# A change to a kernel

A Trainium2 kernel in raw Bass. Each change is traced through the code before it is run; then its result is given, and at the end why.

## The inputs

The reference program's inputs, by name, type and shape:

~~~text
L0_attn_x: float32 [4, 1024, 128]
L0_attn_Wqkv: float32 [128, 384]
L0_attn_Wo: float32 [128, 128]
L0_attn_conv_w: float32 [128, 7]
L0_ffn_gate_W: float32 [128, 8]
L0_ffn_W1: float32 [8, 128, 64]
L0_ffn_b1: float32 [8, 64]
L0_ffn_W2: float32 [8, 64, 128]
L0_ffn_b2: float32 [8, 128]
L0_ffn_Ws1: float32 [128, 64]
L0_ffn_bs1: float32 [64]
L0_ffn_Ws2: float32 [64, 128]
L0_ffn_bs2: float32 [128]
L0_ffn_route_scale: float32 []
~~~

## The kernel

This version passes the check below. Parts that the changes do not touch are left out, as marked.

~~~python
from contextlib import ExitStack
import numpy as np
import concourse.bass as bass
from concourse import mybir
F32 = mybir.dt.float32
BF16 = mybir.dt.bfloat16
ALU = mybir.AluOpType
ACT = mybir.ActivationFunctionType
AX_X = mybir.AxisListType.X
P = 128
HEADS = 8
HD = P // HEADS
# ... lines 13 to 16 left out
NT = T // P
HALF = 512
TPH = HALF // P
EPS = 1e-5
BIG = 3.0e38
PRE = 512
VPRE = 64
LOW = -1
TERMS = [128, 512, 256, 0, 1, 2, 4, 8, 16, 32, 64, LOW]
NM = len(TERMS)
M_LOW = TERMS.index(LOW)
M_128 = TERMS.index(128)
M_TILES = TERMS.index(512)
M_SHIFT = TERMS.index(1)
SHIFTS = TERMS[M_SHIFT:M_LOW]
NV = M_LOW
SLOTS, QUADS = 3, 4
# ... lines 34 to 40 stand in the diff
SHIFT_ROWS = 112
N_SHIFT_DMA = 16 * sum(3 if P - off > SHIFT_ROWS else 2 for off in SHIFTS)
N_PSA_FULL, N_PSA_FREE = 16, 14
PSA_V_TOK, PSA_FK_TOK, PSA_SCORES, PSA_SCORES_T, PSA_X, PSA_K, PSA_Q, PSA_V = range(8)
PSA_AHEAD = 2 * 4
N_PRODUCTS = (4, 8, 11)
N_SOFTMAX_STEPS = 11
N_FIRST_STEPS = 4
N_SUMS, N_SIDE = 4, 2
N_FRONT = 3
N_HIDDEN = 4
X3, C4, LOGITS = range(N_FRONT)
# ... lines 53 to 59 stand in the diff
    return upto(b, N_PSA_FULL, PSA_AHEAD + 2 * use + half + 1)
def psF_bank(u, use):
    return upto(u, N_FRONT + N_HIDDEN, use) % 2
def freed(b, use, half):
    return upto(b, N_PSA_FREE, PSA_AHEAD + 2 * (use - (use > PSA_SCORES_T)) + half + 1)
class Chain:
    def __init__(self, sem, per_batch):
        self.sem, self.per_batch = sem, per_batch
    def start(self, eng, b):
        self.eng, self.b, self.n = eng, b, 0
    def __call__(self, ins):
        self.n += 1
        ins.then_inc(self.sem, 1)
        self.eng.wait_ge(self.sem, upto(self.b, self.per_batch, self.n))
    def done(self):
        assert self.n == self.per_batch, (self.n, self.per_batch)
def block_kernel(nc, x, Wqkv, Wo, conv_w, gate_W, W1, b1, W2, b2, Ws1, bs1, Ws2, bs2, route_scale, out):
    B = x.shape[0]
    x_tok = x.rearrange("b (j p) c -> b p j c", p=P)
    out_tok = out.rearrange("b (j p) c -> b p j c", p=P)
    with ExitStack() as ctx:
# ... lines 81 to 96 left out
        table_load = sb("table_load", [P, 1])
        neg_half = sb("neg_half", [P, NT])
# ... lines 99 to 101 left out
        w1 = sb("w1", [P, CH * P])
        w2 = sb("w2", [P, CH, P])
# ... lines 104 to 106 left out
        row_mean = sb("row_mean", [P, 1 + CH])
# ... lines 108 to 111 left out
        xn3 = sb("xn3", [P, NT, P])
# ... lines 113 to 116 left out
        neg_mean = sb("neg_mean", [P, 3, NT])
        var1, rstd1, nmr1 = sb("var1", [P, NT]), sb("rstd1", [P, NT]), sb("nmr1", [P, NT])
        ss2, var2, rstd2 = sb("ss2", [P, NT]), sb("var2", [P, NT]), sb("rstd2", [P, NT])
        ss3, var3, rstd3, nmr3 = sb("ss3", [P, NT]), sb("var3", [P, NT]), sb("rstd3", [P, NT]), sb("nmr3", [P, NT])
# ... lines 121 to 154 left out
        hid = sb("hid", [P, CH, T])
        y_out = sb("y_out", [P, NT, P])
        psA = psum("psA", [P, 2, HALF])
# ... lines 158 to 170 left out
        ln1_ready, ln2_ready, ln3_ready, ln4_ready = sem("ln1_ready"), sem("ln2_ready"), sem("ln3_ready"), sem("ln4_ready")
# ... lines 172 to 186 left out
        ss2_ready, x2_ready, ss3_ready, xn3_ready = sem("ss2_ready"), sem("x2_ready"), sem("ss3_ready"), sem("xn3_ready")
        front_full, front_free = sem("front_full"), sem("front_free")
        hidden_full, hidden_free = sem("hidden_full"), sem("hidden_free")
        gates_turned, shared_ready = sem("gates_turned"), sem("shared_ready")
        gate_spread, gated = sem("gate_spread"), sem("gated")
        gate_step, gT_ready, experts_summed = sem("gate_step"), sem("gT_ready"), sem("experts_summed")
        last_step, last_var, last_rstd, last_xn3 = sem("last_step"), sem("last_var"), sem("last_rstd"), sem("last_xn3")
# ... lines 194 to 200 left out
        def first_bank(use, half):
            return {PSA_K: psA, PSA_Q: psF, PSA_V: psG, PSA_FK_TOK: psF}[use][:, half, :]
# ... lines 203 to 207 left out
        def product(eng, s, q, t0=0, t1=T):
            off = TERMS[SLOTS * q + s]
            t0 = max(t0, HALF if off == 512 else 0)
            return eng.tensor_tensor(prods[:, QUADS * (s % 2) + q, t0:t1], qT[:, t0:t1],
                                     kT[:, PRE - off + t0:PRE - off + t1], ALU.mult)
        def spread_bank(u, c):
            return psF[:, 3 - c, :] if u == 2 * B - 1 and c >= 2 else psG[:, c % 2, :]
        def x2_of(u):
            return x2[:] if u < 2 * B - 2 else qexp[:].rearrange("p (j c) -> p j c", c=P)
# ... lines 217 to 222 left out
        def hidden_bank(u, c):
            if u < 2 * B - 2:
                return psF[:, psF_bank(u, N_FRONT + c), :]
            return (psF[:, 0, :], psF[:, 1, :], psY[:], psA[:, 0, :])[LAST_BANKS[last_chunk(u, c)]]
        def attended(half):
            return psH[:] if half else psY[:]
        def outputs(u):
            if u < 2 * B - 3:
                return psG[:, 0, :] if u % 2 else psY[:]
            return psY[:] if u == 2 * B - 1 else psA[:, u % 2, :]
        def output_tile(u, n):
            return (psH if u == 2 * B - 1 and n >= TPH // 2 else outputs(u))[:, bass.ts(n, P)]
        def end_parts(u):
            return [range(0, TPH // 2), range(TPH // 2, TPH)] if u == 2 * B - 1 else [range(TPH)]
# ... lines 237 to 240 left out
        def _(sp):
            for half in range(2):
                tiles = slice(half * TPH, (half + 1) * TPH)
                sp.dma_start(x_in[:, tiles], x_tok[0][:, tiles]).then_inc(first_ld[half], 16)
# ... lines 245 to 254 left out
            for part in range(3):
                sp.dma_start(w2[8 * part:8 * part + 8, 4, :], b2).then_inc(ffn_ld, 16)
# ... lines 257 to 268 left out
            def load_residual(b):
                sp.wait_ge(x2_ready, upto(b, NT, 0))
# ... lines 271 to 279 left out
            def store(u):
                for part in end_parts(u):
# ... lines 282 to 285 left out
                    else:
                        sp.wait_ge(out_ready[1], upto(u // 2, TPH, part[-1] + 1))
                    tiles = slice(u % 2 * TPH + part[0], u % 2 * TPH + part[-1] + 1)
                    sp.dma_start(out_tok[u // 2][:, tiles], y_out[:, tiles]).then_inc(out_stored[u % 2], 16)
# ... lines 290 to 305 left out
        def _(pool):
            nc.gpsimd.memset(neg_half[:], -0.5)
# ... lines 308 to 332 left out
            def more_constants():
# ... lines 334 to 344 left out
                nc.gpsimd.memset(neg_half[0:1, 0:1], -0.5).then_inc(consts_ready, 1)
            def gate_constants():
                for part in range(3):
                    v = gate_sel[:].rearrange("r c (a n) -> r c a n", a=2)
                    nc.gpsimd.affine_select(out=v, in_=v, compare_op=ALU.not_equal, fill=1.0, base=-EXPERTS * part,
                                            pattern=[[-2, 4], [-1, 2], [0, HID]],
                                            channel_multiplier=1).then_inc(pool_set, 1)
                    pool.wait_ge(pool_set, 4 + part)
                nc.gpsimd.memset(neg_half[0:1, 0:1], -0.5).then_inc(consts_ready, 1)
            def rstd_of(var, src, scale, rstd, step, value, cols):
                nc.gpsimd.tensor_scalar(var[:, cols], src, scale, EPS, ALU.mult, ALU.add).then_inc(step, 1)
                pool.wait_ge(step, value)
                return nc.gpsimd.tensor_tensor(rstd[:, cols], var[:, cols], neg_half[:, cols], ALU.pow)
            def first_rstds():
                for half in range(2):
                    cols = slice(half * TPH, (half + 1) * TPH)
                    pool.wait_ge(first_var, half + 1)
                    nc.gpsimd.tensor_tensor(rstd1[:, cols], var1[:, cols], neg_half[:, cols],
                                            ALU.pow).then_inc(first_rstd, 1)
            def ln1(b):
                pool.wait_ge(stats1, upto(b - 1, 1, 1))
                if b >= 3:
                    pool.wait_ge(ln3_ready, 2 * (b - 2))
                nc.gpsimd.tensor_scalar(neg_mean[:, b % 3, :], mv[:, :, 0], -1.0, 0.0, ALU.mult, ALU.add)
                rstd_of(var1, mv[:, :, 1], 1.0, rstd1, ln1_step, upto(b - 1, 2, 1), slice(0, NT)).then_inc(ln1_step, 1)
                pool.wait_ge(ln1_step, upto(b - 1, 2, 2))
                nc.gpsimd.tensor_tensor(nmr1[:], neg_mean[:, b % 3, :], rstd1[:], ALU.mult).then_inc(ln1_ready, 1)
            def add_tap(b, into, tap, added):
                nc.gpsimd.dma_start(tap_home(b, into), tap_home(b, tap), accum_op=ALU.add).then_inc(added, N_DMA)
# ... lines 374 to 385 left out
                pool.wait_ge(sums_added, N_DMA * upto(b - 1, N_SUMS, 2))
                add_tap(b, 0, 6, sums_added)
                pool.wait_ge(sums_added, N_DMA * upto(b - 1, N_SUMS, 3))
                pool.wait_ge(side_added, N_DMA * upto(b - 1, N_SIDE, 2))
                add_tap(b, 0, 2, sums_added)
            def ln2(u):
                pool.wait_ge(ss2_ready, u + 1)
                cols = slice(u % 2 * TPH, (u % 2 + 1) * TPH)
                rstd_of(var2, ss2[:, cols], 1.0 / P, rstd2, ln2_step, u + 1, cols).then_inc(ln2_ready, 1)
            def ln3(u):
                pool.wait_ge(ss3_ready, u + 1)
                cols = slice(u % 2 * TPH, (u % 2 + 1) * TPH)
                rstd_of(var3, ss3[:, cols], 1.0 / P, rstd3, ln3_step, upto(u, 2, 1), cols).then_inc(ln3_step, 1)
                pool.wait_ge(ln3_step, upto(u, 2, 2))
                nc.gpsimd.tensor_tensor(nmr3[:, cols], neg_mean[:, u // 2 % 3, cols], rstd3[:, cols],
# ... lines 401 to 408 stand in the diff
                for i, part in enumerate(end_parts(u)):
                    pool.wait_ge(ss4_ready, u + 1 + i)
                    cols = slice(u % 2 * TPH + part[0], u % 2 * TPH + part[-1] + 1)
                    rstd_of(var4, ss4[:, cols], 1.0 / P, rstd4, ln4_step, u + 1 + i, cols).then_inc(ln4_ready, 1)
            def add_residual(u):
                tiles = slice(0, TPH)
                pool.wait_ge(out_scaled, u // 2 + 1)
                nc.gpsimd.dma_start(y_out[:, tiles, :], x2[:, tiles, :], accum_op=ALU.add).then_inc(x2_added, N_DMA)
            first_rstds()
            constants()
            more_constants()
            gate_constants()
            for b in range(B + 1):
                attn, ffn, more = b < B, b >= 1, b < B - 1
                u0, u1 = 2 * b - 2, 2 * b - 1
# ... lines 424 to 444 left out
        def _(act):
            def copy(dst, src):
                return nc.scalar.activation(dst, src, ACT.Copy)
            def evacuate(b, use, half, dst):
                act.wait_ge(psA_full, filled(b, use, half))
                copy(dst, psA[:, half, :]).then_inc(psA_free, 1)
            def normalise1(b, tiles=range(NT)):
                act.wait_ge(ln1_ready, upto(b - 1, 1, 1))
                act.wait_ge(psA_free, freed(b - 2, PSA_X, 1))
                for j in tiles:
                    nc.scalar.activation(xn[:, j, :], x_in[:, j, :], ACT.Identity, bias=nmr1[:, j:j + 1],
                                         scale=rstd1[:, j:j + 1]).then_inc(xn_ready, 1)
            def first_normalise():
                act.wait_ge(first_normed, 1)
                for j in range(TPH):
                    last = nc.scalar.activation(xn[:, j, :], x_in[:, j, :], ACT.Identity, bias=nmr1[:, j:j + 1],
                                                scale=rstd1[:, j:j + 1])
                last.then_inc(first_xn[0], 1)
# ... lines 463 to 516 left out
            def token_major_fk(b):
                for half in range(2):
                    act.wait_ge(psA_full, filled(b, PSA_FK_TOK, half))
                    copy(fk_tok[:, half * TPH:(half + 1) * TPH, :].rearrange("p j c -> p (j c)"),
                         psA[:, half, :] if b else first_bank(PSA_FK_TOK, half)).then_inc(psA_free, 1)
# ... lines 522 to 531 left out
            def norm2(u):
                act.wait_ge(y_ready, u + 1)
                for n, j in enumerate(unit_tiles(u)):
                    last = nc.scalar.activation(squares[:, j, :], attended(u % 2)[:, bass.ts(n, P)], ACT.Square,
                                                accum_out=ss2[:, j:j + 1])
                last.then_inc(ss2_ready, 1)
            def norm3_squares(u):
                for n, j in enumerate(unit_tiles(u)):
                    act.wait_ge(x2_ready, upto(u, TPH, n + 1))
                    last = nc.scalar.activation(squares[:, j, :], x2_of(u)[:, j, :], ACT.Square,
                                                bias=neg_mean[:, u // 2 % 3, j:j + 1], accum_out=ss3[:, j:j + 1])
                last.then_inc(ss3_ready, 1)
            def normalise3(u):
                act.wait_ge(ln3_ready, u + 1)
                for j in unit_tiles(u):
                    last = nc.scalar.activation(xn3[:, j, :], x2_of(u)[:, j, :], ACT.Identity, bias=nmr3[:, j:j + 1],
                                                scale=rstd3[:, j:j + 1])
                last.then_inc(xn3_ready, 1)
# ... lines 550 to 555 left out
            def gate_logits(u):
                act.wait_ge(front_full, upto(u, N_FRONT, 3))
                if u:
                    act.wait_ge(gate_step, upto(u - 1, N_GATE_STEPS, 1))
                nc.scalar.activation(gexp[:], front(u, LOGITS)[:, 0:TPH * EXPERTS].rearrange("p (j e) -> p j e", e=EXPERTS),
                                     ACT.Exp, scale=-1.0).then_inc(front_free, 1)
            def hidden(u, chunks):
                if u == 0:
                    act.wait_ge(ffn_ld, N_FFN_LD)
                for c in chunks:
                    act.wait_ge(hidden_full, upto(u, N_HIDDEN, c + 1))
                    nc.scalar.activation(hid[:, c, half_cols(u)], hidden_bank(u, c), ACT.Gelu,
                                         bias=b1c[:, c:c + 1]).then_inc(hidden_free, 1)
            def shared_hidden(u):
                nc.scalar.activation(hid[HID:P, 4, half_cols(u)], gate_shared[HID:P, half_cols(u)], ACT.Gelu,
                                     bias=bs1c[HID:P, :]).then_inc(shared_ready, 1)
            def gates_expert_major(u):
                act.wait_ge(gates_turned, u + 1)
                copy(gT[:, u % 2, :], turned_gates(u)).then_inc(gT_ready, 1)
# ... lines 575 to 577 left out
            def norm4(u):
                kept = squares if u == 2 * B - 2 else squares4
                if u == 2 * B - 1:
                    act.wait_ge(ln4_step, u - 1)
                for i, part in enumerate(end_parts(u)):
                    act.wait_ge(experts_summed, u + 1 + i)
                    for n in part:
                        j = unit_tiles(u)[n]
                        last = nc.scalar.activation(kept[:, n, :], output_tile(u, n), ACT.Square,
                                                    accum_out=ss4[:, j:j + 1])
                    last.then_inc(ss4_ready, 1)
            def scale_outputs(u):
# ... lines 590 to 592 left out
                for j in range(TPH):
                    last = nc.scalar.activation(y_out[:, j, :], outputs(u)[:, bass.ts(j, P)], ACT.Copy,
                                                scale=rstd4[:, j:j + 1])
                last.then_inc(out_scaled, 1)
# ... lines 597 to 603 left out
            for b in range(B + 1):
                attn, ffn, more = b < B, b >= 1, b < B - 1
                u0, u1 = 2 * b - 2, 2 * b - 1
                if attn:
# ... lines 608 to 616 left out
                    if ffn:
                        if more:
                            normalise1(b + 1, range(TPH, NT))
                        hidden(u0, range(0, 2))
                        gates_expert_major(u0)
                        gate_rows(u0)
                        hidden(u0, range(2, 4))
# ... lines 624 to 630 left out
                    if ffn:
                        normalise3(u1)
# ... lines 633 to 637 left out
                    if ffn:
                        hidden(u1, range(0, 2))
                        norm4(u0)
                    if more:
                        evacuate_q(b + 1)
                    if ffn:
                        scale_outputs(u0)
                        hidden(u1, range(2, 4))
                        shared_hidden(u1)
                        gates_expert_major(u1)
                        gate_rows(u1)
                    if more:
# ... lines 650 to 652 left out
                        norm3_squares(2 * b)
                        norm2(2 * b + 1)
                        normalise3(2 * b)
                        evacuate_v(b + 1)
                        scale_taps(b + 1, range(0, 1))
                        token_major_v(b + 1)
                        evacuate_x3(2 * b)
                        scale_taps(b + 1, range(1, 2))
                        token_major_fk(b + 1)
                        evacuate_shared(2 * b)
                        scale_taps(b + 1, range(2, 3))
                        if ffn:
                            norm4(u1)
                        scale_taps(b + 1, range(3, 4))
                    else:
                        norm2(2 * b)
# ... lines 669 to 692 stand in the diff
        def _(dve):
            nc.vector.memset(w1[:, 4 * P:5 * P], 0.0).then_inc(w_zeroed, 1)
            nc.vector.memset(w2[:, 4, :], 0.0).then_inc(w_zeroed, 1)
            nc.vector.memset(hid[0:32, 4, :], 1.0)
            nc.vector.memset(hid[32:HID, 4, :], 0.0)
            nc.vector.memset(ksum_sel[:], 0.0).then_inc(zeros_set, 1)
            def first_norm():
                first_chain.start(dve, 0)
                for half in range(2):
                    dve.wait_ge(first_ld[half], N_DMA)
                    tiles = range(half * TPH, (half + 1) * TPH)
                    cols = slice(half * TPH, (half + 1) * TPH)
                    for j in tiles:
                        last = nc.vector.bn_stats(bn[:, j, :], x_in[:, j, :])
                    first_chain(last)
                    for j in tiles:
                        last = nc.vector.bn_aggr(mv[:, j, :], bn[:, j, :])
                    first_chain(last)
                    nc.vector.tensor_scalar(var1[:, cols], mv[:, cols, 1], EPS, None, ALU.add).then_inc(first_var, 1)
                for half in range(2):
                    cols = slice(half * TPH, (half + 1) * TPH)
                    dve.wait_ge(first_rstd, half + 1)
                    nc.vector.scalar_tensor_tensor(out=nmr1[:, cols], in0=mv[:, cols, 0], scalar=-1.0,
                                                   in1=rstd1[:, cols], op0=ALU.mult,
                                                   op1=ALU.mult).then_inc(first_normed, 1)
                dve.wait_ge(first_normed, 2)
                for j in range(TPH, NT):
                    last = nc.vector.tensor_scalar(xn[:, j, :], x_in[:, j, :], rstd1[:, j:j + 1], nmr1[:, j:j + 1],
                                                   ALU.mult, ALU.add)
                last.then_inc(first_xn[1], 1)
                nc.vector.tensor_scalar(neg_mean[:, 0, :], mv[:, :, 0], -1.0, None, ALU.mult)
                for half in range(2):
                    dve.wait_ge(psA_full, filled(-1, PSA_X, half))
                    nc.vector.tensor_copy(xnT[0][:, bass.ts(half, HALF)], psA[:, half, :]).then_inc(first_turned, 1)
                dve.wait_ge(ident_ready, 1)
                dve.wait_ge(conv_ld, 16)
                nc.vector.tensor_tensor(tap_diag, ident[:].unsqueeze(1).to_broadcast([P, TAPS, P]),
                                        cw[:].unsqueeze(2).to_broadcast([P, TAPS, P]), ALU.mult).then_inc(taps_spread, 1)
            def stats(b):
                dve.wait_ge(x_in_ld, upto(b, N_DMA, 0))
                for j in range(NT):
                    last = nc.vector.bn_stats(bn[:, j, :], x_in[:, j, :])
                last.then_inc(bn_done, 1)
                dve.wait_ge(bn_done, upto(b - 1, 1, 1))
                for j in range(NT):
                    last = nc.vector.bn_aggr(mv[:, j, :], bn[:, j, :])
                last.then_inc(stats1, 1)
            def centre_weights():
# ... lines 741 to 743 left out
                nc.vector.tensor_reduce(row_mean[:, 0:1], wo[:], AX_X, ALU.add)
                dve.wait_ge(ffn_ld, N_FFN_LD)
                nc.vector.tensor_reduce(row_mean[:, 1:1 + CH], w2[:], AX_X, ALU.add).then_inc(w_means, 1)
                dve.wait_ge(w_means, 1)
                nc.vector.tensor_scalar(row_mean[:], row_mean[:], 1.0 / P, None, ALU.mult).then_inc(w_means, 1)
                dve.wait_ge(w_means, 2)
                nc.vector.tensor_scalar(wo[:], wo[:], row_mean[:, 0:1], None, ALU.subtract)
                nc.vector.tensor_tensor(w2[:], w2[:], row_mean[:, 1:1 + CH].unsqueeze(2).to_broadcast([P, CH, P]),
                                        ALU.subtract).then_inc(w_centred, 1)
            def key_features(b):
                dve.wait_ge(k_feat, upto(b, 1, 1))
                nc.vector.scalar_tensor_tensor(out=fkT[:], in0=kexp[:], scalar=1.0, in1=fkT[:], op0=ALU.min,
                                               op1=ALU.add, accum_out=ksum[:]).then_inc(fk_ready, 1)
            def query_features(b):
                dve.wait_ge(q_feat, upto(b, 1, 1))
                nc.vector.scalar_tensor_tensor(out=fqT[:], in0=qexp[:], scalar=1.0, in1=fqT[:], op0=ALU.min,
                                               op1=ALU.add).then_inc(fq_ready, 1)
# ... lines 761 to 777 left out
            def linear_state(b, beside):
                dve.wait_ge(fk_ready, upto(b, 1, 1))
                nc.vector.tensor_scalar(ksum_sel[:, 16:16 + HEADS], head_sel[:], ksum[:], None, ALU.mult)
                beside(0)
                dve.wait_ge(kv_summed, upto(b, 1, 1))
                nc.vector.tensor_tensor(kv[:], psY[:, 0:P], head_mask[:], ALU.mult).then_inc(kv_ready, 1)
# ... lines 784 to 790 left out
            def softmax_logits(b):
                dve.wait_ge(psA_full, filled(b, PSA_SCORES_T, 1))
                softmax_chain.start(dve, b)
                pz = psA[:].rearrange("p a (j r) -> p (a j) r", r=P)
                z0 = 32 * (M_LOW // SLOTS) + HEADS * (M_LOW % SLOTS)
                nc.vector.tensor_scalar(zden[:], pz[:, :, z0:z0 + HEADS], 1e-6, None, ALU.add)
                for half in range(2):
                    ins = nc.vector.tensor_tensor(
                        prob[:, half * TPH:(half + 1) * TPH].rearrange("p j (q s) h -> p (j q) (s h)", s=SLOTS),
                        psA[:, half, :].rearrange("p (r c) -> p r c", c=32)[:, :, 0:SLOTS * HEADS],
                        mask[:, half * TPH:(half + 1) * TPH].rearrange("p j (q s) h -> p (j q) (s h)", s=SLOTS),
                        ALU.add)
# ... lines 803 to 807 left out
            def softmax_weights(b):
                dve.wait_ge(prob_ready, upto(b, 1, 1))
                over_terms(ALU.add, den)
                softmax_chain(nc.vector.reciprocal(den[:], den[:]))
                softmax_chain(nc.vector.tensor_tensor(prob[:], prob[:],
                                                      den[:].unsqueeze(2).to_broadcast([P, NT, NM, HEADS]),
                                                      ALU.mult))
            def weigh_low(b):
                softmax_chain(nc.vector.reciprocal(zden[:], zden[:]))
                dve.wait_ge(low_ready, upto(b, 1, 1))
                for half, src in enumerate((psH, psY)):
                    tiles = slice(half * TPH, (half + 1) * TPH)
                    w = zden[:, tiles, :].unsqueeze(3).to_broadcast([P, TPH, HEADS, HD])
                    ins = nc.vector.tensor_tensor(low_terms[:, tiles].rearrange("p j (h d) -> p j h d", d=HD),
                                                  src[:].rearrange("p (j h d) -> p j h d", h=HEADS, d=HD),
                                                  w, ALU.mult)
                ins.then_inc(low_used, 1)
            def weigh(b, j, beside):
# ... lines 826 to 830 left out
                def term(m0, m1, src):
                    w = prob[:, j, m0:m1, :].unsqueeze(3).to_broadcast([P, m1 - m0, HEADS, HD])
                    dst = terms[:, j % TERM_BUFS, m0:m1, :].rearrange("p m (h d) -> p m h d", d=HD)
                    return nc.vector.tensor_tensor(dst, src.rearrange("p m (h d) -> p m h d", d=HD), w, ALU.mult)
# ... lines 835 to 844 left out
            def add_conv(b, half):
# ... lines 846 to 850 left out
                cols = bass.ts(half, HALF)
                nc.vector.tensor_tensor(hT[:, cols], psH[:], convT[b % 2][:, cols], ALU.add).then_inc(hT_ready, 1)
            def residual(u, beside=lambda n: None):
# ... lines 854 to 860 left out
                for j in range(half * TPH, (half + 1) * TPH):
                    nc.vector.scalar_tensor_tensor(out=x2_of(u)[:, j, :], in0=attended(half)[:, bass.ts(j % TPH, P)],
                                                   scalar=rstd2[:, j:j + 1],
                                                   in1=x_res[:, j, :], op0=ALU.mult, op1=ALU.add).then_inc(x2_ready, 1)
                    beside(j % TPH)
            def last_variance():
                u, tiles = 2 * B - 1, slice(TPH, NT)
                scratch = tapT[0][:, 0:HALF].rearrange("p (j c) -> p j c", c=P)
                dve.wait_ge(ss2_ready, u + 1)
                dve.wait_ge(x_res_ld, upto(u // 2, N_DMA, N_DMA))
                last_chain.start(dve, 0)
                for n, j in enumerate(range(TPH, NT)):
                    ins = nc.vector.scalar_tensor_tensor(out=scratch[:, n, :], in0=attended(1)[:, bass.ts(n, P)],
                                                         scalar=2.0 / P, in1=x_res[:, j, :], op0=ALU.mult, op1=ALU.mult,
                                                         accum_out=cross[:, n:n + 1])
                last_chain(ins)
                dve.wait_ge(ln2_ready, u + 1)
                last_chain(nc.vector.scalar_tensor_tensor(out=var3[:, tiles], in0=ss2[:, tiles], scalar=1.0 / P,
                                                          in1=rstd2[:, tiles], op0=ALU.mult, op1=ALU.mult))
                last_chain(nc.vector.tensor_tensor(var3[:, tiles], var3[:, tiles], cross[:], ALU.add))
                last_chain(nc.vector.tensor_tensor(var3[:, tiles], var3[:, tiles], rstd2[:, tiles], ALU.mult))
# ... lines 882 to 893 stand in the diff
                den_, sig, score, eq, cand, one1, rest, one2, both, g = (t[:] for t in gtmp)
                m1, c1, m2, c2, msum, mrec = (t[:] for t in gmax)
                tt, ts, red = nc.vector.tensor_tensor, nc.vector.tensor_scalar, nc.vector.tensor_reduce
                rec, copy = nc.vector.reciprocal, nc.vector.tensor_copy
                def spread(t):
                    return t.unsqueeze(2).to_broadcast(bc)
                for n in steps:
                    if n == 0:
                        dve.wait_ge(front_free, upto(u, N_FRONT, 3))
                    if n or u:
                        dve.wait_ge(gate_step, upto(u, N_GATE_STEPS, n))
                    if n == 0:
                        ins = ts(den_, gexp[:], 1.0, None, ALU.add)
                    elif n == 1:
                        ins = rec(sig, den_)
                    elif n == 2:
                        ins = ts(score, sig, rscale[:], None, ALU.mult)
# ... lines 911 to 914 left out
                    elif n == 5:
                        ins = tt(cand, eq, first_pref[:], ALU.mult)
# ... lines 917 to 920 left out
                    elif n == 8:
                        ins = nc.vector.scalar_tensor_tensor(out=rest, in0=one1, scalar=-BIG, in1=score,
                                                             op0=ALU.mult, op1=ALU.add)
# ... lines 924 to 927 left out
                    elif n == 11:
                        ins = tt(cand, eq, first_pref[:], ALU.mult)
# ... lines 930 to 933 left out
                    elif n == 14:
                        ins = tt(both, one1, one2, ALU.add)
                    elif n == 15:
                        ins = tt(both, both, score, ALU.mult)
                    elif n == 16:
                        ins = tt(msum, m1, m2, ALU.add)
                    elif n == 17:
                        ins = rec(mrec, msum)
                    elif n == 18:
                        ins = tt(g, both, spread(mrec), ALU.mult)
# ... lines 944 to 956 left out
            def gate_hidden(u, chunks):
                cols = bass.ts(u % 2, HALF)
                for c in chunks:
                    dve.wait_ge(gate_spread, upto(u, 4, c + 1))
                    if u % 2 == 0 or u == 2 * B - 1:
                        dve.wait_ge(hidden_free, upto(u, N_HIDDEN, c + 1))
                    nc.vector.tensor_tensor(hid[:, c, cols], hid[:, c, cols], spread_bank(u, c),
                                            ALU.mult).then_inc(gated, 1)
            def finish(u):
                if u >= 2:
                    dve.wait_ge(out_stored[u % 2], upto(u // 2, N_DMA, 0))
                for i, part in enumerate(end_parts(u)):
                    dve.wait_ge(ln4_ready, u + 1 + i)
                    for n in part:
                        j = u % 2 * TPH + n
                        nc.vector.scalar_tensor_tensor(out=y_out[:, j, :], in0=output_tile(u, n), scalar=rstd4[:, j:j + 1],
                                                       in1=x2_of(u)[:, j, :], op0=ALU.mult,
                                                       op1=ALU.add).then_inc(out_ready[u % 2], 1)
# ... lines 975 to 977 left out
            for b in range(B + 1):
# ... lines 979 to 985 left out
                if attn:
# ... lines 987 to 1008 left out
                    if ffn:
                        gate_hidden(u0, range(0, 2))
                    weigh_low(b)
                    if ffn:
                        gate_hidden(u0, range(2, 4))
                    softmax_weights(b)
                    for j in range(NT):
                        def two_gate_steps(n):
                            if ffn and 1 <= j <= TPH:
                                gates(u1, range(2 * (3 * (j - 1) + n), 2 * (3 * (j - 1) + n + 1)))
                        weigh(b, j, two_gate_steps)
                        if ffn:
                            if j == 6 or j == 7 and more:
                                gate_hidden(u1, range(2 * (j - 6), 2 * (j - 5)))
                        if j == TPH:
                            add_conv(b, 0)
                    if not more:
                        residual(2 * b)
                    add_conv(b, 1)
                    if more:
# ... lines 1029 to 1040 stand in the diff
                        gates(u1, range(done, step))
# ... lines 1042 to 1049 stand in the diff
        def _(pe):
            def claim_psA(b, use, half):
                if use == PSA_X:
                    if b >= 0:
                        pe.wait_ge(scores_read, upto(b, 2, half + 1))
                elif use == PSA_SCORES and b == 0:
                    pe.wait_ge(psA_free, freed(b, PSA_V_TOK, half))
                elif use == PSA_V_TOK:
                    pe.wait_ge(psA_free, freed(b - 1, PSA_V, half))
                else:
                    pe.wait_ge(psA_free, freed(b, use - 1, half))
            def turn(b, use, src):
                for j in range(NT):
                    h, cols = bank(j)
                    if j % TPH == 0 and use == PSA_X and b < 0:
                        pe.wait_ge(first_xn[h], 1)
                    if b == 0 and use == PSA_FK_TOK:
                        dst = first_bank(use, h)
                    else:
                        dst = psA[:, h, :]
                        if j % TPH == 0:
                            claim_psA(b, use, h)
                    ins = pe.transpose(dst[:, cols], src(j), ident[:])
                    if j % TPH == TPH - 1:
                        ins.then_inc(psA_full, 1)
            def project(b, use, part):
                for half in range(2):
                    claim_psA(b, use, half)
                    pe.matmul(psA[:, half, :], wqkv[:, bass.ts(part, P)], xnT[(b + 1) % 2][:, bass.ts(half, HALF)],
# ... lines 1079 to 1083 left out
            def first_projection(use, part, half):
                ins = pe.matmul(first_bank(use, half), wqkv[:, bass.ts(part, P)], xnT[0][:, bass.ts(half, HALF)],
# ... lines 1086 to 1115 left out
            def linear_state(b, first):
                if not first:
                    pe.wait_ge(x2_ready, upto(b, NT, -TPH))
# ... lines 1119 to 1122 left out
            def sum_heads(b, s):
# ... lines 1124 to 1127 left out
                for half in range(2):
                    if s == 0:
                        claim_psA(b, PSA_SCORES, half)
                    cols = bass.ts(half, HALF)
                    for q in range(QUADS):
# ... lines 1133 to 1137 left out
                        ins = pe.matmul(psA[32 * q:32 * q + 32, half, :], ksum_sel[:] if low else slot_sel[:, s, :],
                                        fqT[:, cols] if low else prods[:, QUADS * (s % 2) + q, cols],
# ... lines 1140 to 1146 left out
            def low(b):
                pe.wait_ge(kv_ready, b + 1)
                if b:
                    pe.wait_ge(x2_ready, upto(b, NT, 0))
# ... lines 1151 to 1166 left out
                ins.then_inc(terms_summed, 1)
            def output(b, half):
                pe.wait_ge(hT_ready, upto(b, 2, half + 1))
                if b and not half:
                    pe.wait_ge(out_scaled, b)
                for j in range(TPH * half, TPH * (half + 1)):
                    dst = attended(half)[:, bass.ts(j % TPH, P)]
                    pe.matmul(dst, hT[:, bass.ts(j, P)], wo[:], start=True, stop=False)
                    ins = pe.matmul(dst, xnT[b % 2][:, bass.ts(j, P)], ident[:], is_transpose=True, start=False, stop=True)
                ins.then_inc(y_ready, 1)
            def unit_tiles(u):
                return range(u % 2 * TPH, (u % 2 + 1) * TPH)
            def half_cols(u):
                return bass.ts(u % 2, HALF)
            def turn_x3(u):
                if u == 2 * B - 1:
# ... lines 1183 to 1192 stand in the diff
            def gate_logits(u):
                if 0 < u < 2 * B - 1:
                    pe.wait_ge(hidden_free, upto(u, N_HIDDEN, 0))
                pe.wait_ge(front_free, upto(u, N_FRONT, 1))
                pe.matmul(front(u, C4), w1[:, 4 * P:5 * P], x3T[:, half_cols(u)], start=True, stop=True).then_inc(front_full, 1)
            def turn_logits(u):
                pe.wait_ge(front_free, upto(u, N_FRONT, 2))
                for n, j in enumerate(unit_tiles(u)):
                    ins = pe.transpose(front(u, LOGITS)[:, bass.ts(n, EXPERTS)], gate_shared[0:EXPERTS, bass.ts(j, P)],
                                       ident[0:EXPERTS, 0:EXPERTS])
                ins.then_inc(front_full, 1)
            def hidden(u, chunks):
                for c in chunks:
                    k = last_chunk(u, c)
                    if k in (2, 3):
                        pe.wait_ge(front_free, upto(u + 1, N_FRONT, 2))
                    elif k > 3:
                        before = max(i for i in range(k) if LAST_BANKS[i] == LAST_BANKS[k])
                        pe.wait_ge(hidden_free, upto(2 * B - 2, N_HIDDEN, before + 1))
                    elif k >= 0:
                        pe.wait_ge(front_free, upto(u, N_FRONT, N_FRONT - k))
                    elif c >= 2:
                        pe.wait_ge(hidden_free, upto(u, N_HIDDEN, c - 1))
                    else:
                        pe.wait_ge(front_free, upto(u, N_FRONT, c + 2))
                    pe.matmul(hidden_bank(u, c), w1[:, bass.ts(c, P)], x3T[:, half_cols(u)],
                              start=True, stop=True).then_inc(hidden_full, 1)
            def gates_expert_major(u):
                if 0 < u < 2 * B - 1:
                    pe.wait_ge(gated, upto(u, 4, 0))
                pe.wait_ge(gate_step, upto(u, N_GATE_STEPS, N_GATE_STEPS))
                dst = turned_gates(u)
                for n in range(TPH):
                    ins = pe.transpose(dst[:, bass.ts(n, P)], gparts[:, n].rearrange("p a e -> p (a e)"), identb[:])
                ins.then_inc(gates_turned, 1)
            def spread_gates(u, chunks):
                for c in chunks:
                    if c == 0 and u == 0:
                        pe.wait_ge(consts_ready, 3)
                    if c == 0 and u % 2 == 0 and 0 < u < 2 * B - 2:
                        pe.wait_ge(out_ready[1], upto(u // 2, TPH, 0))
                    if c < 2:
                        pe.wait_ge(gT_ready, u + 1)
                    if u == 2 * B - 1 and c >= 2:
                        pe.wait_ge(hidden_free, upto(u, N_HIDDEN, 2 * c - 2))
# ... lines 1238 to 1244 stand in the diff
                    pe.wait_ge(low_used, u // 2 + 2)
                pe.wait_ge(hidden_free, upto(u, N_HIDDEN, 4))
# ... lines 1247 to 1258 stand in the diff
                    pe.transpose(bank[:, bass.ts(k % TPH, P)], ident[:], ident[:])
            pe.wait_ge(ident_ready, 1)
            keep_busy(WARM_UP, psG[:, 0, :])
            pe.wait_ge(wqkv_ld, 16)
            turn_x(0)
            first_projections()
            for b in range(B + 1):
                attn, ffn, more = b < B, b >= 1, b < B - 1
                u0, u1 = 2 * b - 2, 2 * b - 1
                if attn:
                    if b == 0:
                        token_major_v(b)
                        pe.wait_ge(consts_ready, 1)
                        first_conv(0, range(0, 4))
                    sum_heads(b, 0)
                    if b == 0:
# ... lines 1275 to 1277 left out
                    if ffn:
                        turn_logits(u0)
                        if b >= 2:
                            experts_out(u0 - 1, range(TPH - 1, TPH))
# ... lines 1282 to 1287 left out
                    if ffn:
                        hidden(u0, range(0, 2))
                    turn_scores(b)
                    low(b)
                    if ffn:
                        gates_expert_major(u0)
                    if b == 0:
                        first_conv(1, range(1, TAPS))
                        keep_busy(FIRST_FILL_X, psF[:, 0, :])
                    if ffn:
                        hidden(u0, (2,))
                        spread_gates(u0, range(0, 2))
                        hidden(u0, (3,))
                    if more:
                        turn_x(b + 1)
                    if not more:
                        pe.wait_ge(scores_read, 2 * B)
                        keep_busy(FILL_LAST, psA[:, 0, :])
                    if ffn:
                        spread_gates(u0, range(2, 4))
                    if more and ffn:
                        pe.wait_ge(hidden_free, upto(u1, N_HIDDEN, -1))
                        keep_busy(FILL_K, front(u1, X3))
                    if more:
                        project_k(b + 1)
                    else:
                        keep_busy(FILL_LAST, psA[:, 0, :])
                    if ffn:
                        turn_x3(u1)
                        experts_out(u0, (0,))
                        gate_logits(u1)
                        experts_out(u0, (1,))
                        turn_logits(u1)
                        experts_out(u0, range(2, TPH))
                        hidden(u1, range(0, 2))
                    if b == 0:
                        pe.wait_ge(w_centred, 1)
                    for j in range(NT):
                        if ffn:
                            if j == 2:
                                hidden(u1, range(2, 4))
                            if j == 4:
                                gates_expert_major(u1)
# ... lines 1331 to 1336 left out
                            output(b, 0)
                    if more:
                        if ffn:
                            pe.wait_ge(gated, upto(u1, 4, 4))
                        keep_busy(FILL_OUT, psG[:, 1, :])
                    else:
                        spread_gates(u1, range(2, 4))
                    output(b, 1)
                    if more:
                        project_v(b + 1)
                        if ffn:
                            experts_out(u1, range(0, 2))
                        token_major_v(b + 1)
                        turn_x3(2 * b)
                        if ffn:
                            experts_out(u1, range(2, 3))
# ... lines 1353 to 1373 stand in the diff
                    hidden(u1, (0,))
                    spread_gates(u0, (2,))
# ... lines 1376 to 1381 stand in the diff
                    spread_gates(u1, range(0, 4))
                    experts_out(u0, range(2, TPH))
                    experts_out(u1)
_INS = ['L0_attn_x', 'L0_attn_Wqkv', 'L0_attn_Wo', 'L0_attn_conv_w', 'L0_ffn_gate_W', 'L0_ffn_W1', 'L0_ffn_b1',
        'L0_ffn_W2', 'L0_ffn_b2', 'L0_ffn_Ws1', 'L0_ffn_bs1', 'L0_ffn_Ws2', 'L0_ffn_bs2', 'L0_ffn_route_scale']
def kernel(**inputs):
    import concourse.bacc as bacc
    from concourse.bass_utils import run_bass_kernel_spmd
    nc = bacc.Bacc("TRN2", target_bir_lowering=False, num_devices=1)
    arrays, args = {}, []
    for name in _INS:
        a = np.ascontiguousarray(inputs[name])
        if a.ndim == 0:
            a = a.reshape(1)
        arrays[name] = a
        args.append(nc.dram_tensor(name, a.shape, mybir.dt.from_np(a.dtype), kind="ExternalInput").ap())
# ... lines 1398 to 1402 left out
~~~

## The check

Each version is built for the chip and then run in the instruction-level simulator with its race detector on. The run must end, and the outputs must be finite and agree with the reference within bounds. A version can fail by a data race, a semaphore race, a deadlock, NaN or inf, wrong values, a read of memory that it has not written, or a refusal by the build. The simulator fills memory that was never written with NaN and refuses most reads of bytes that still belong to an earlier tile.

## Change 1, to the kernel above

~~~diff
--- before.py
+++ after.py
@@ -34,7 +34,6 @@
 TERM_BUFS = 4
 WARM_UP = 20
 FIRST_FILL_X = 12
-FILL_FRONT = 5
 FILL_LAST, FILL_K, FILL_OUT = 12, 18, 14
 CH = 5
 N_DMA = 16
@@ -53,7 +52,7 @@
 N_GATE_STEPS = 24
 N_LAST_STEPS = 4
 LAST_BANKS = (0, 1, 2, 3, 0, 1, 2, 0)
-LAST_GATE_STEPS = (12, 15, 18, 21)
+LAST_GATE_STEPS = (11, 14, 17, N_GATE_STEPS)
 def upto(b, per_batch, n):
     return b * per_batch + n
 def filled(b, use, half):
@@ -401,8 +400,11 @@
                                         ALU.mult).then_inc(ln3_ready, 1)
             def last_ln3():
                 pool.wait_ge(last_var, 1)
-                nc.gpsimd.tensor_tensor(rstd3[:, TPH:NT], var3[:, TPH:NT], neg_half[:, TPH:NT],
-                                        ALU.pow).then_inc(last_rstd, 1)
+                cols = slice(TPH, NT)
+                nc.gpsimd.tensor_tensor(rstd3[:, cols], var3[:, cols], neg_half[:, cols], ALU.pow).then_inc(last_rstd, 1)
+                pool.wait_ge(last_rstd, 1)
+                nc.gpsimd.tensor_tensor(nmr3[:, cols], neg_mean[:, (B - 1) % 3, cols], rstd3[:, cols],
+                                        ALU.mult).then_inc(ln3_ready, 1)
             def ln4(u):
                 if u == 2 * B - 1:
                     pool.wait_ge(out_ready[1], upto(B - 1, TPH, 0))
@@ -669,24 +671,26 @@
                         nc.scalar.activation(table_load[:], neg_half[:, 0:1], ACT.Exp)
                         norm3_squares(2 * b)
                         norm2(2 * b + 1)
-                        normalise3(2 * b)
                 else:
                     evacuate_x3(u0)
                     evacuate_shared(u0)
                     gate_logits(u0)
+                    act.wait_ge(x2_ready, upto(u1, TPH, TPH))
+                    normalise3(u1)
                     evacuate_x3(u1)
-                    norm4(u0 - 1)
                     evacuate_shared(u1)
                     gate_logits(u1)
-                    hidden(u0, range(0, 2))
+                    nc.scalar.activation(table_load[:], neg_half[:, 0:1], ACT.Gelu)
                     gates_expert_major(u0)
-                    hidden(u0, range(2, 4))
+                    hidden(u0, range(0, 4))
                     gate_rows(u0)
                     shared_hidden(u0)
-                    hidden(u1, range(0, 4))
+                    hidden(u1, range(0, 3))
+                    gates_expert_major(u1)
+                    hidden(u1, range(3, 4))
                     shared_hidden(u1)
-                    gates_expert_major(u1)
                     gate_rows(u1)
+                    norm4(u0 - 1)
                     norm4(u0)
                     norm4(u1)
         @block.vector
@@ -882,12 +886,11 @@
                 nc.vector.scalar_tensor_tensor(out=var3[:, tiles], in0=var3[:, tiles], scalar=EPS,
                                                in1=mv[:, tiles, 1], op0=ALU.add, op1=ALU.add).then_inc(last_var, 1)
             def last_normalise():
-                u = 2 * B - 1
-                dve.wait_ge(last_rstd, 1)
-                dve.wait_ge(x2_ready, upto(u, TPH, TPH))
-                for j in range(TPH, NT):
-                    last = nc.vector.tensor_scalar(xn3[:, j, :], x2_of(u)[:, j, :], neg_mean[:, u // 2 % 3, j:j + 1],
-                                                   rstd3[:, j:j + 1], ALU.add, ALU.mult)
+                u = 2 * B - 2
+                dve.wait_ge(ln3_ready, u + 1)
+                for j in range(TPH):
+                    last = nc.vector.tensor_scalar(xn3[:, j, :], x2_of(u)[:, j, :], rstd3[:, j:j + 1], nmr3[:, j:j + 1],
+                                                   ALU.mult, ALU.add)
                 last.then_inc(last_xn3, 1)
             def gates(u, steps):
                 bc = [P, TPH, EXPERTS]
@@ -1029,12 +1032,12 @@
                         residual(2 * b)
                     else:
                         gate_hidden(u1, range(2, 4))
+                        last_normalise()
                     if more:
                         key_features(b + 1)
                 else:
                     last_variance()
                     residual(u1)
-                    last_normalise()
                     gates(u0, range(0, 24))
                     done = 0
                     for c, step in enumerate(LAST_GATE_STEPS):
@@ -1042,8 +1045,8 @@
                         gate_hidden(u0, (c,))
                         done = step
                     gates(u1, range(done, N_GATE_STEPS))
+                    gate_hidden(u1, range(0, 4))
                     finish(u0 - 1)
-                    gate_hidden(u1, range(0, 4))
                     finish(u0)
                     finish(u1)
         @block.tensor
@@ -1183,10 +1186,10 @@
                     pe.wait_ge(front_free, upto(u, N_FRONT, 0))
                 elif u:
                     pe.wait_ge(hidden_free, upto(u, N_HIDDEN, -1))
-                if u == 2 * B - 1:
+                if u == 2 * B - 2:
                     pe.wait_ge(last_xn3, 1)
                 else:
-                    pe.wait_ge(xn3_ready, u + 1)
+                    pe.wait_ge(xn3_ready, u if u == 2 * B - 1 else u + 1)
                 for n, j in enumerate(unit_tiles(u)):
                     ins = pe.transpose(front(u, X3)[:, bass.ts(n, P)], xn3[:, j, :], ident[:])
                 ins.then_inc(front_full, 1)
@@ -1238,7 +1241,7 @@
                     elif c >= 2 or u == 2 * B - 1:
                         pe.wait_ge(gated, upto(u, 4, c - 1))
                     pe.matmul(spread_bank(u, c), gate_sel[:, c, :], gT[:, u % 2, :], start=True, stop=True).then_inc(gate_spread, 1)
-            def experts_out(u, tiles=range(TPH)):
+            def experts_out(u, tiles=range(TPH), chunks=(CH - 1, *range(CH - 1))):
                 if u >= 2 * B - 3:
                     pe.wait_ge(scores_read, 2 * B)
                 elif u % 2 == 0:
@@ -1247,12 +1250,12 @@
                 pe.wait_ge(shared_ready, upto(u, 2, 2))
                 for n in tiles:
                     j = u % 2 * TPH + n
-                    for c in (CH - 1, *range(CH - 1)):
+                    for c in chunks:
                         if n == tiles[0] and c < CH - 1:
                             pe.wait_ge(gated, upto(u, 4, c + 1))
                         ins = pe.matmul(output_tile(u, n), hid[:, c, bass.ts(j, P)], w2[:, c, :],
                                         start=(c == CH - 1), stop=(c == CH - 2))
-                    if n in [part[-1] for part in end_parts(u)]:
+                    if n in [part[-1] for part in end_parts(u)] and chunks[-1] == CH - 2:
                         ins.then_inc(experts_summed, 1)
             def keep_busy(n, bank=psH):
                 for k in range(n):
@@ -1353,21 +1356,21 @@
                         token_major_fk(b + 1)
                         gate_logits(2 * b)
                     elif ffn:
-                        experts_out(u1, range(0, 2))
+                        experts_out(u1, (0,))
                 else:
-                    spare = psA[:, 0, :]
+                    first_part, second_part = (CH - 1, 0, 1), (2, 3)
                     turn_x3(u0)
-                    experts_out(u0 - 1, range(2, 3))
+                    experts_out(u0 - 1, (1,), first_part)
                     gate_logits(u0)
-                    experts_out(u0 - 1, range(3, TPH))
+                    experts_out(u0 - 1, (1,), second_part)
                     turn_logits(u0)
-                    keep_busy(FILL_FRONT, spare)
+                    hidden(u0, range(0, 2))
                     turn_x3(u1)
-                    hidden(u0, (0,))
+                    experts_out(u0 - 1, (2,), first_part)
                     gate_logits(u1)
-                    keep_busy(FILL_FRONT, spare)
+                    experts_out(u0 - 1, (2,), second_part)
                     turn_logits(u1)
-                    hidden(u0, range(1, 3))
+                    hidden(u0, (2,))
                     gates_expert_major(u0)
                     hidden(u0, (3,))
                     spread_gates(u0, range(0, 2))
@@ -1376,6 +1379,7 @@
                     hidden(u1, (1,))
                     spread_gates(u0, (3,))
                     hidden(u1, range(2, 4))
+                    experts_out(u0 - 1, (3,))
                     experts_out(u0, (0,))
                     gates_expert_major(u1)
                     experts_out(u0, (1,))
~~~

### Trace

1. Hunks, in order.
- Constants: `FILL_FRONT` goes; `LAST_GATE_STEPS` becomes (11, 14, 17, 24).
- Pool `last_ln3`: adds `nmr3[:, TPH:NT]` and an increment of `ln3_ready`.
- ACT: `normalise3(2 * b)` leaves the `not more` branch; the tail gets `normalise3(u1)`, a Gelu table load, a new order of `hidden`, and a later `norm4(u0 - 1)`.
- DVE: `last_normalise` now serves unit 2B-2, called in the last attention pass; `finish(u0 - 1)` moves after `gate_hidden(u1, ...)`.
- PE `turn_x3`: `last_xn3` for 2B-2, `xn3_ready >= u` for 2B-1.
- PE `experts_out`: a `chunks` parameter (psA bank 1, `w2`, `hid`), with the increment conditional on it.
- PE tail: `experts_out(u0 - 1, ...)` is cut into tiles 1, 2, 3 at later places; `hidden(u0, 0..1)` moves earlier; the fills go.

2. Normalisation counts. `normalise3` runs for units 0 to 2B-3 and then 2B-1, so `xn3_ready` reaches 2B-2 and then 2B-1. For u = 2B-1 the wait is `xn3_ready >= u`, that is 2B-1, which matches. Unit 2B-2 waits `last_xn3 >= 1`, which DVE raises. `ln3_ready` is 2B-1 after `ln3(2B-2)` and 2B after `last_ln3`; ACT's `normalise3(u1)` waits u1+1 = 2B. The counts agree.

3. Arithmetic and operands. Old: (x2 + neg_mean) * rstd3. New: x2 * rstd3 + nmr3, with `nmr3 = neg_mean * rstd3`, index `(B - 1) % 3`, equal to `u // 2 % 3` for u = 2B-1. Pool waits `last_rstd >= 1` before it reads `rstd3`, which the Trainium skill on the GPSIMD engine asks for only across cores; here it is present anyway. The DVE form takes two pointer scalars, which must share one dtype; `rstd3` and `nmr3` come from the same `sb` helper call. The operation is legal.

4. Can DVE block in `last_normalise`? It waits `ln3_ready >= 2B-1`. That needs `ss3_ready`, raised by ACT's `norm3_squares(2 * b)`, which waits on `x2_ready` from `residual(2 * b)`; that call stands above on DVE under `if not more`. Both `add_conv` calls also precede it, so PE's outputs are not held back. Pool's call order is left out (424 to 444). Nothing printed closes a cycle.
   The old `xn3[:, 0:4]` readers are PE's transposes for 2B-4; DVE passed `gates(2B-4)`, whose `front_free` wait follows those transposes' evacuation.

5. Gate loop. The steps give `gates(u1)` ranges 0-11, 11-14, 14-17, 17-24, each followed by `gate_hidden(u0, (c,))`; the closing range(24, 24) is empty. All 24 steps are issued once.

6. Split accumulation in psA bank 1. Unit u0-1 = 2B-3 is odd, so `outputs` is `psA[:, 1, :]`. Tile 1 issues chunks 4, 0, 1 (start at 4), then `gate_logits(u0)`, then 2, 3 (stop at 3). A start clears the whole bank's written-bits on the quadrants it writes, here all four, but no other group in bank 1 starts in that gap if `front(u0, C4)` lies elsewhere; `front` is left out. The `hidden(u0, 0)` and `hidden(u0, 1)` banks are psF 0 and 1, guarded by `front_free` 3 and 2 of u0. Whether `front(u1, ...)` touches psF 1 is likewise in left-out lines. The increment comes only for n = 3 with the default chunks, whose last is 3 = CH-2: once for the unit, as `norm4(u0 - 1)` needs.

7. The delayed tile 3 reads `hid`. The question is whether those bytes still belong to unit 2B-3. PE reads `hid[:, c, bass.ts(j, P)]` with j = u % 2 * TPH + n = 4 + 3 = 7, so columns 896 to 1023. ACT's `hidden(u1)` writes `hid[:, c, half_cols(u)]` with u1 = 2B-1, also odd: columns 512 to 1023. The two overlap in chunks 0 to 3, and `shared_hidden(u1)` overlaps in chunk 4, partitions HID to P.

8. The order between them. New PE tail: `hidden(u1, (0,))`, `spread_gates(u0, (2,))`, `hidden(u1, (1,))`, `spread_gates(u0, (3,))`, `hidden(u1, range(2, 4))`, then `experts_out(u0 - 1, (3,))`. ACT writes chunk c as soon as `hidden_full >= upto(u1, 4, c + 1)`, which PE raises before the tile 3 matmuls are issued.
   Chunk 0: PE's `hidden(u1, 3)` has k = 7, bank 0, `before` = 4, so it waits `hidden_free >= upto(2B-2, 4, 5)`, which is ACT's completion of `hidden(u1, 0)`. Tile 3 therefore always reads unit 2B-1's chunk 0 in place of 2B-3's gated one.
   Chunks 1, 2, 3: after `hidden_full` nothing makes ACT wait for the tile 3 matmuls, and PE's waits in `experts_out(2B-3)` are `hidden_free >= upto(2B-3, 4, 4)`, `shared_ready >= upto(2B-3, 2, 2)` and `gated` of 2B-3, all long satisfied. PE's earlier k = 7 wait covers u1's chunk 0 only. ACT's write of chunk 2 and PE's read of it are unordered.

9. Did something close this before? In the old text ACT ran `norm4(u0 - 1)` right after `evacuate_x3(u1)`; its `experts_summed >= u0` wait came after all of unit 2B-3's matmuls and ahead of every `hidden(u1)` write. The change moves that wait behind `gate_rows(u1)`. The engines run in parallel and are tied only by semaphores, as the Trainium skill's architecture overview states, so the missing wait leaves the pair open.

10. Tiles 1 and 2. They are issued before `turn_logits(u1)` on PE, and `hidden(u1)` completes later on that engine in program order, so `hidden_full` covers them. Only tile 3 is exposed.

11. Remaining deadlock check. ACT waits `gates_turned` for u1 before `hidden(u1, 3)`. PE reaches `gates_expert_major(u1)` after `experts_out(u0, (0,))`, which needs `gated` of u0 up to 4; DVE supplies that after `gate_step` 24 and `gate_spread`, neither needing `hidden(u1, 3)`. `finish(u0 - 1)` after `gate_hidden(u1)` needs only `spread_gates(u1)` and `hidden_free`, both supplied. Pool's `ln4(u1)` wait on `out_ready[1]` follows from `finish(u0 - 1)`. No cycle appears.

12. Weighing. The printed lines order everything else that can be traced. The fault is tile 3 of unit 2B-3 reading `hid` half 1 while ACT rewrites it for unit 2B-1: chunk 0 is stale-by-overwrite on every schedule, and chunks 1 to 4 are unordered against ACT's Gelu writes. Wrong values would follow at the output, but the race detector should meet the unordered accesses during the run, before any comparison. The forecast is a data race on `hid`.

Verdict before the run: it fails with a data race (chance of passing: 4 in 100).

### Result

The version failed with a data race.

~~~text
RaceCondition: Single-core race (core 0)
READ(hid) without proper synchronization with prior op WRITE(hid) which is Activation instruction #322, but this READ is only synchronized with Activation instructions through #321.
Prior Instruction I-1013 : ACT Activation wait:S[hidden_full]>=30 out=[dt.float32@hid_set+1536:[[5120, 128], [1, 512]]] in=[dt.float32@psF_set+512:[[1024, 128], [1, 512]], dt.float32@b1c_set+1:[[4, 128], [1, 1]], 1, 0] func=ActivationFunctionType.Gelu  update:S[hidden_free]++1
Current Instruction I-3663 :  PE Matmult wait:S[gated]>=22 out=[dt.float32@psA_set+896:[[1024, 128], [1, 128]]] in=[dt.float32@w2_set+128:[[640, 128], [1, 128]], dt.float32@hid_set+1920:[[5120, 128], [1, 128]]] start_tensor_calc=False stop_tensor_calc=False tile_size=(128, 128) tile_position=(0, 0) 
~~~

## Trying a fix

Step 8 found this: ACT #322 (`hidden_full` >= 30, `hid_set+1536`) writes unit 7's chunk 1; PE I-3663 (`gated` >= 22, `hid_set+1920`) reads it for unit 5's tile 3. That tile must be issued before the first `hidden(u1, ...)`, restoring both order and values.

~~~diff
--- before.py
+++ after.py
@@ -1375,4 +1375,5 @@
                     hidden(u0, (3,))
                     spread_gates(u0, range(0, 2))
+                    experts_out(u0 - 1, (3,))
                     hidden(u1, (0,))
                     spread_gates(u0, (2,))
@@ -1380,5 +1381,4 @@
                     spread_gates(u0, (3,))
                     hidden(u1, range(2, 4))
-                    experts_out(u0 - 1, (3,))
                     experts_out(u0, (0,))
                     gates_expert_major(u1)
~~~

PE matmuls complete in program order, so every `hidden_full` count of unit 2B-1 now follows tile 3's reads, and ACT's Gelu writes, chunk 4 included, follow that count. The moved tile waits only on counts already reached, and `experts_summed` keeps its order. The remaining risk is a second fault in the reordered ACT or DVE tail, where `front`, `turned_gates` and `gate_rows` are left out. Nothing printed shows one. Chance of passing: 87 in 100.

The patched version passed the check.

The run confirms that issuing tile 3 before `hidden(u1, (0,))` removes the race and gives right values; the patched version was not run on a chip. The patch cures the fault. It takes back only the place of tile 3 after `hidden(u1, range(2, 4))`. "That tile must be issued before the first `hidden(u1, ...)`" is too strong: between `hidden(u1, (1,))` and `range(2, 4)` would do, by the printed waits (not run), with `norm4(u0 - 1)` back ahead of ACT's `hidden(u1, ...)`.

## Why change 1 failed

The deciding rule, that engines are ordered only by semaphores, is in the Trainium skill's architecture overview. Before the change two things protected these bytes: PE's own order, tile 3 ahead of every `hidden(u1, ...)` matmul, and ACT's `norm4(u0 - 1)` ahead of its `hidden(u1, ...)`. A chip would be harmed, since tile 3 reads another unit's chunk 0 by the code's own order (not run).

The trace in hindsight. Steps 7 to 9 decided it. The message settles chunk 1, and its limit at #321 fits step 8's chunk 0 wait: chunk 0's write (likely #321) is ordered and not reported, although its value is wrong.

Step 8 is false in "Chunks 1, 2, 3: after `hidden_full` nothing makes ACT wait", and step 12 in "chunks 1 to 4 are unordered". ACT's `gates_expert_major(u1)` stands before `hidden(u1, range(3, 4))` and `shared_hidden(u1)`, and waits `gates_turned`, which PE raises after tile 3. Only chunks 1 and 2 are unordered.

Step 3's "same `sb` helper call" is false: two calls, one line. Step 9 names only the wait in `norm4(u0 - 1)`; PE's old order closed the pair too, and it is what the patched version restores. Step 8's list of waits omits `scores_read` >= 2B, which tile 0 of the same unit had already passed. Step 11's "needs only" is false: `finish(u0 - 1)` also waits `out_stored` and `ln4_ready`, the latter behind ACT's moved `norm4(u0 - 1)`. Steps 4 and 6 rest partly on left-out lines, as does step 8's bank index through `last_chunk`.

To carry over. When a change delays a buffer's last reader or moves a wait later on the overwriting engine, check that the overwrite still waits, directly or through other engines, on something raised after that read, and follow each chunk separately through the in-order waits on both engines.
